# A change to a kernel

A Trainium2 kernel in raw Bass. Each change is traced through the code before it is run; then its result is given, and at the end why.

## The inputs

From the reference program:

~~~python
kernel_name = 'mk_adaln_d1_jaxref_r4_5ee368'
~~~

The reference program's inputs, by name, type and shape:

~~~text
L0_attn_x: float32 [4, 512, 512]
L0_attn_wq: float32 [512, 3072]
L0_attn_wkv_a: float32 [512, 192]
L0_attn_wkv_b: float32 [128, 4096]
L0_attn_wo: float32 [2048, 512]
L0_ffn_wa: float32 [512, 16]
L0_ffn_rg: float32 [16, 512, 256]
L0_ffn_rgb: float32 [16, 256]
L0_ffn_rw1: float32 [16, 512, 256]
L0_ffn_rb1: float32 [16, 256]
L0_ffn_rw2: float32 [16, 256, 512]
L0_ffn_rb2: float32 [16, 512]
L0_ffn_sg: float32 [2, 512, 256]
L0_ffn_sgb: float32 [2, 256]
L0_ffn_sw1: float32 [2, 512, 256]
L0_ffn_sb1: float32 [2, 256]
L0_ffn_sw2: float32 [2, 256, 512]
L0_ffn_sb2: float32 [2, 512]
L0_c: float32 [4, 512]
L0_wmod: float32 [512, 3072]
~~~

## The kernel

This version passes the check below. Parts that the changes do not touch are left out, as marked.

~~~python
from contextlib import ExitStack
import numpy as np
import concourse.bass as bass
from concourse import mybir
ALU = mybir.AluOpType
ACT = mybir.ActivationFunctionType
AX = mybir.AxisListType
F32 = mybir.dt.float32
F32R = mybir.dt.float32r
BF16 = mybir.dt.bfloat16
I32 = mybir.dt.int32
U32 = mybir.dt.uint32
B, S, D = 4, 512, 512
H, NOPE, ROPE, VD, LORA = 16, 128, 64, 128, 128
E, SH, F = 16, 2, 256
P = 128
DC = D // P
FC = F // P
TB = S // P
NT = B * TB
QD = NOPE + ROPE
KVD = NOPE + VD
SCALE = 1.0 / float(np.sqrt(NOPE + ROPE))
EPS = 1e-5
HALF = ROPE // 2
TOP = 2
PB = P
# ... lines 28 to 33 stand in the diff
    def after(self, ins):
        ins.then_inc(self.sem, 1)
        self.wait()
    def wait(self):
        self.n += 1
        self.eng.wait_ge(self.sem, self.base + self.n)
class Kernel:
    def __init__(self, nc, ctx, ins, out):
        self.nc, self.ctx, self.out = nc, ctx, out
        self.ins = ins
        self.sems = []
        d = lambda name, shape, dt: nc.dram_tensor(name, shape, dt, kind="Internal").ap()
        self.mod_d = d("mod_d", [B, VECS * D], F32)
# ... lines 47 to 49 left out
        self.kpe_d = d("kpe_d", [B, P, 2, S], F32)
        self.c_d = d("c_d", [B, P, TB, 2, P], F32)
        self.qpe_d = d("qpe_d", [B, H, P, S], F32)
        self.mhl_d = d("mhl_d", [H // 2, P, 2, 2, D], F32)
        self.w1s_d = d("w1s_d", [NE, P, DC, 2, 2 * F], F32)
        self.w2s_d = d("w2s_d", [NE, P, FC, 2, D], F32)
# ... lines 56 to 63 stand in the diff
    def ps(self, name, shape, dt, ctx):
        return ctx.enter_context(self.nc.psum_tensor(name, shape, dt))
    def sem(self, name):
        self.sems.append(self.nc.alloc_semaphore(name=name))
        return self.sems[-1]
# ... lines 69 to 74 left out
    last = None
# ... lines 76 to 78 left out
        last = nc.tensor.matmul(out, sl, mh, start=False, stop=n == len(pairs) - 1)
    return last
def stage_weights(K, N, modcol):
# ... lines 82 to 86 left out
    with ExitStack() as ctx:
        sb = lambda n, s, d: K.sb(n, s, d, ctx)
# ... lines 89 to 112 left out
        tr, ev_q, ev_k, mm = K.sem("w_tr"), K.sem("w_ev_q"), K.sem("w_ev_k"), K.sem("w_mm")
        hi_w, lo_w = K.sem("w_hi"), K.sem("w_lo")
        step_s = K.sem("w_step_s")
        K.x_in, K.t_in = K.sem("p_x_in"), K.sem("p_t_in")
# ... lines 117 to 274 left out
def stage_project(K, N, modcol):
    nc = K.nc
    NQ = H * ROPE
    NC = LORA + ROPE
# ... lines 279 to 281 left out
    with ExitStack() as ctx:
        sb = lambda n, s, d: K.sb(n, s, d, ctx)
# ... lines 284 to 294 left out
        qs = sb("p_qs", [P, 2, 4, S], F32R)
        x = N.x
        hf = N.acc[:, 0:2]
        cf = N.acc[:, 2]
        kr = N.acc[:, 3]
# ... lines 300 to 306 stand in the diff
        pq = K.ps("p_pq", [P, 2, 2, S], F32, ctx)
        w_in, wc_in, t_in, w_hi, w_lo = (K.sem("p_w_in"), K.sem("p_wc_in"), K.t_in, K.sem("p_w_hi"), K.sem("p_w_lo"))
        x_in, pch, dch = K.x_in, K.sem("p_pch"), K.sem("p_dch")
# ... lines 310 to 322 left out
        with nc.Block() as block:
            @block.sync
            def _(sp):
                def load_x(b):
                    sp.dma_start(x[:, :, :], K.ins["L0_attn_x"][bass.ds(b, 1)].rearrange("a (t p) n -> p (a t) n", p=P)).then_inc(x_in, 16)
                sp.dma_start(wcst[:, :, :], K.ins["L0_attn_wkv_a"].rearrange("(c p) n -> p c n", p=P)).then_inc(wc_in, 16)
# ... lines 329 to 365 left out
            def _(pool):
# ... lines 367 to 369 left out
                def add(b, g):
# ... lines 371 to 391 left out
            def _(act):
                def h_high(b, j, v, c):
                    act.wait_ge(x_t, b * DC + c + 1)
                    act.wait_ge(out_h[v], j * 16 + 16)
                    nc.scalar.activation(hT[:, v, c, 0], px[:, c % 2], ACT.Identity, bias=mc[:, v, 0, c:c + 1],
                                         scale=mc[:, v, 1, c:c + 1]).then_inc(h_hi, 1)
# ... lines 398 to 561 left out
class SecondNorm:
    def __init__(self, K, ctx):
        self.K = K
        sb = lambda n, s, d: K.sb(n, s, d, ctx)
# ... lines 566 to 573 stand in the diff
        self.ve = sb("n_ve", [P, TB], F32)
        self.rs = sb("n_rs", [P, TB], F32)
        self.half = sb("n_half", [P, TB], F32)
    def sems(self, pre):
        s = lambda n: self.K.sem(pre + n)
# ... lines 579 to 588 stand in the diff
            pool.dma_start(self.t[:, e], ins[e:e + 1, :].broadcast_to([P, D])).then_inc(self.loaded, 16)
        pool.wait_ge(self.loaded, 16 * SH)
        self.chain.after(nc.gpsimd.tensor_tensor(self.b2[:, :], self.t[:, 0], self.t[:, 1], ALU.add))
# ... lines 592 to 599 stand in the diff
        x, t, h = self.x, self.t, self.h
        size = 1 if freed is None else TB
        def tiles(out, a, b_, op, sem):
            for i in range(0, TB, size):
                ins = tt(out[:, i:i + size], a[:, i:i + size], b_(i), op)
                if sem is ch.sem:
                    ins.then_inc(sem, 1)
                    ch.n += 1
            if sem is ch.sem:
                pool.wait_ge(ch.sem, ch.base + ch.n)
            else:
                ins.then_inc(sem, 1)
        row = lambda v: lambda i: self.rows[:, v:v + 1].broadcast_to([P, size, D])
        tile_of = lambda src: lambda i: src[:, i:i + size]
        tiles(t, self.acc, row(0), ALU.mult, ch.sem)
        if freed is None:
            nc.gpsimd.memset(self.acc[:, :, :], 0.0).then_inc(self.acc_used, 1)
        else:
            pool.sem_inc(freed, 1)
# ... lines 619 to 621 left out
        for i in range(TB):
            nc.gpsimd.tensor_scalar(self.h[:, i], self.x[:, i], self.mv[:, i, 0:1], self.rs[:, i:i + 1],
                                    ALU.subtract, ALU.mult).then_inc(ch.sem, 1)
            ch.n += 1
        pool.wait_ge(ch.sem, ch.base + ch.n)
        tiles(h, h, row(2), ALU.mult, ch.sem)
        tiles(h, h, row(1), ALU.add, ch.sem)
        if ready is None:
            pool.dma_start(K.h2_d[b * S:(b + 1) * S].rearrange("(t p) n -> p t n", p=P), h[:, :, :]).then_inc(self.h2_out, 16)
        else:
            pool.sem_inc(ready, 1)
# ... lines 633 to 646 left out
def stage_attention(K, N):
# ... lines 648 to 654 left out
    with ExitStack() as ctx:
        sb = lambda n, s, d: K.sb(n, s, d, ctx)
# ... lines 657 to 683 left out
        c_in, landed, landed_c = K.sem("a_c_in"), K.sem("a_landed"), K.sem("a_landed_c")
# ... lines 685 to 700 left out
        def run(eng, pair, pause=None):
# ... lines 702 to 723 left out
        with nc.Block() as block:
            @block.sync
            def _(sp):
# ... lines 727 to 735 left out
                def raw(i, e, q, shared):
                    g_, w_, d_ = ("sg", "sw1", "sw2") if shared else ("rg", "rw1", "rw2")
                    one = bass.ds(e, 1)
                    row = slice(q * P, (q + 1) * P)
# ... lines 740 to 797 left out
            def _(pool):
# ... lines 799 to 810 left out
                pool.dma_start(pr[0], K.ins["c_const"][1]).then_inc(mask_in, 16)
                load_c(0)
                pool.wait_ge(h_in[0], 16)
                pool.sem_inc(landed_h, 1)
                pool.wait_ge(b_in[0], 32)
                pool.sem_inc(landed, 1)
                pool.wait_ge(c_in, 16)
                pool.sem_inc(landed_c, 1)
# ... lines 819 to 822 left out
                pool.sem_inc(landed_h, 1)
                pool.wait_ge(b_in[1], 32)
                pool.sem_inc(landed, 1)
# ... lines 826 to 832 stand in the diff
                    load_c(b)
                    if b + 1 < B:
# ... lines 835 to 838 left out
                    pool.sem_inc(landed_c, 1)
                    if b + 1 < B:
                        pool.wait_ge(h_in[(b + 1) % 2], 16 * ((b + 1) // 2 + 1))
                        pool.sem_inc(landed_h, 1)
                        pool.wait_ge(b_in[(b + 1) % 2], 32 * ((b + 1) // 2 + 1))
                        pool.sem_inc(landed, 1)
                    pool.wait_ge(ac, b * (PAIRS * TB) + TB)
                    pool.wait_ge(N.loaded, 16 * SH + 32 * b)
# ... lines 847 to 851 left out
                pool.wait_ge(N.loaded, 16 * SH + 32 * B)
            @block.scalar
            def _(act):
# ... lines 855 to 859 left out
                def q_high(g):
                    act.wait_ge(qp, g + 1)
                    nc.scalar.activation(qT[:, 0], psX[:, :], ACT.Copy, scale=SCALE).then_inc(q_hi, 1)
# ... lines 863 to 970 left out
            def _(pe):
# ... lines 972 to 1038 left out
                pe.sem_inc(ot, 1)
# ... lines 1040 to 1046 left out
def stage_ffn(K, N):
    nc = K.nc
    NU = SH * FC
    LAST = B - 1
    RS = 3
    XS = 4
    NA = 8
    NS = E + E * E + NBLK + P
    JL = NBLK // XS
    with ExitStack() as ctx:
        sb = lambda n, s, d, c=ctx: K.sb(n, s, d, c)
        w1 = sb("s_w1", [P, SH, DC, 2, 2 * F], F32R)
        w2 = sb("s_w2", [P, SH, FC, 2, D], F32R)
        ring1 = sb("s_ring1", [P, B, DC, 2, S], F32R)
        ring2 = sb("s_ring2", [P, RS, FC, 2, D], F32R)
        hT = ring1
        yT = ring2[:, 1:RS].rearrange("p r f s n -> p (r f) s n")
        got = ring1[:, 0:RS].rearrange("p r c s n -> p (r c s) n").bitcast(F32)
        ys = sb("s_y", [P, 2, D], F32)
        gbr = sb("s_gb", [P, D], F32)
        with ExitStack() as own:
# ... lines 1068 to 1074 stand in the diff
            bs = sb("s_bs", [P, 2, 2 * F], F32R, own)
# ... lines 1076 to 1101 stand in the diff
        tt = free[:, 5 * NT * E:5 * NT * E + E * E].rearrange("p (e f) -> p e f", f=E)
        cmp = free[:, 0:NBLK * E].rearrange("p (k e) -> p k e", e=E)
        yo = N.t[:, 0:2]
        y2 = N.t[:, 3].rearrange("p (u f) -> p u f", u=2)
# ... lines 1106 to 1111 stand in the diff
        po = K.ps("s_po", [P, 2, D], F32, ctx)
        px = K.ps("s_px", [P, S], F32, ctx)
        pl = K.ps("s_pl", [P, S], F32, ctx)
        pr, pn = pl[:, 0:NT * E], pl[:, NT * E:NT * E + E]
        py = pl[:, 0:FC * PB]
        pgf = pg[:, :, :, :].rearrange("p a b n -> p (a b) n")
        sem = lambda n: K.sem("s_" + n)
        many = lambda n, c: [K.sem(f"s_{n}{i}") for i in range(c)]
        hx_in, sw1_in, sw2_in, wa_in = many("hx_in", 2), many("sw1_in", SH), many("sw2_in", SH), sem("wa_in")
        gb_in, bt_in, bt_out, c_in, br_in = sem("gb_in"), sem("bt_in"), sem("bt_out"), sem("c_in"), sem("br_in")
        h3_ok, acc_free, base3 = sem("h3_ok"), sem("acc_free"), sem("base3")
        bias_t, bias_ok, wa_hi, wa_ok = sem("bias_t"), sem("bias_ok"), sem("wa_hi"), sem("wa_ok")
# ... lines 1124 to 1128 left out
        pos_ok, tab_ok = sem("pos_ok"), sem("tab_ok")
        xs_out = many("xs_out", B)
        pre_in, rw_in, landed = many("pre_in", RS), many("rw_in", RS), sem("landed")
# ... lines 1132 to 1140 stand in the diff
        spot = lambda c, b: po[:, 1] if b and c % 2 else (px[:, :] if b else pgf[:, c])
        def blocks(eng, step):
            for u in range(XS):
                step(0, u)
            with eng.Fori(1, JL - 1) as j:
                for u in range(XS):
                    step(j, u)
            for j in (JL - 1, JL):
                for u in range(XS):
                    if j * XS + u < NBLK:
                        step(j, u)
        def left(j, u, n):
            return not isinstance(j, int) or j * XS + u + n < NBLK
        def past(j, u, n):
            return not isinstance(j, int) or j * XS + u >= n
        tiles_m = [[], [0, 1], [2, 3], [4, 5]]
        tiles_t = [[6, 7], [8, 9], [10, 11], [12, 13]]
        tiles_e = [14, 15]
        with nc.Block() as block:
# ... lines 1160 to 1166 stand in the diff
                                     K.w1s_d[e].rearrange("p c s n -> p (c s n)")).then_inc(s1, 16)
                    if dst2 is not None:
                        sp.dma_start(dst2.rearrange("p f s n -> p (f s n)").bitcast(F32),
                                     K.w2s_d[e].rearrange("p f s n -> p (f s n)")).then_inc(s2, 16)
                def sums(b):
                    sp.dma_start(bt[:, :, :], K.base_d[b].rearrange("t p n -> p t n")).then_inc(bt_in, 16)
                def gbs(b):
                    sp.dma_start(gbr[:, :], K.mod_d[b:b + 1, 5 * D:6 * D].broadcast_to([P, D])).then_inc(gb_in, 16)
# ... lines 1175 to 1182 stand in the diff
                sp.dma_start(bst[SH:2 * SH], K.ins["L0_ffn_sb1"]).then_inc(wa_in, 16)
                weights(w1[:, 0], None, E, sw1_in[0], None)
                rows(1, 1)
                sp.wait_ge(x_t, DC)
                rows(2, 0)
                weights(w1[:, 1], None, E + 1, sw1_in[1], None)
                for e in range(SH):
                    weights(None, w2[:, e], E + e, None, sw2_in[e])
                gbs(0)
                sp.wait_ge(acc_free, 1)
                sums(0)
                sp.wait_ge(up, NU)
                weights(ring1[:, 0], ring2[:, 0], 0, pre_in[0], pre_in[0])
                sp.wait_ge(base3, 1)
                sp.dma_start(small, K.ins["c_small"].broadcast_to([P, NS])).then_inc(c_in, 16)
                sp.dma_start(row[:, 0:1], K.ins["c_row"]).then_inc(c_in, 16)
                sp.dma_start(trif, K.ins["c_const"][2]).then_inc(c_in, 16)
                for p in (0, 32):
                    for n, (name, o) in enumerate((("rgb", 0), ("rb1", F))):
                        sp.dma_start(braw[p:p + E, 0, o:o + F], K.ins["L0_ffn_" + name]).then_inc(br_in, 16)
                    sp.dma_start(braw[p:p + E, 1], K.ins["L0_ffn_rb2"]).then_inc(br_in, 16)
# ... lines 1204 to 1208 left out
                weights(ring1[:, 1], None, 1, pre_in[1], None)
                sp.wait_ge(xs_out[2], 16 * TB * TOP)
                rows(0, 0)
                keep(1)
                gbs(2)
                sp.wait_ge(bt_out, 32)
# ... lines 1215 to 1255 stand in the diff
                for i in range(NA):
                    sp.wait_ge(o_out[i], 16 * (NT // NA))
            @block.gpsimd
            def _(pool):
                N.chain = Chain(pool, N.pch)
                nc.gpsimd.memset(ones[:, :], 1.0).then_inc(zero, 1)
                N.steps(pool, LAST, 0, N.x[:, :, :], acc_free, h3_ok)
                pool.sem_inc(base3, 1)
                def spread(b, src):
                    for t in range(TB):
                        for k in range(TOP):
                            n = b * TB + t
                            pool.indirect_dma_start(out=K.xs_d, out_offset=bass.IndirectOffsetOnAxis(ap=pos[:, k, n:n + 1], axis=0),
                                                    in_=src[:, t], in_offset=None).then_inc(xs_out[b], 16)
                pool.wait_ge(pos_ok, 1)
                pool.wait_ge(hx_in[0], 32)
# ... lines 1272 to 1308 stand in the diff
                    act.wait_ge(x_t, turn(c, b) + 1)
                    nc.scalar.activation(hT[:, b, c, 0], spot(c, b), ACT.Copy).then_inc(h_hi, 1)
                def logits(b):
                    act.wait_ge(lg, b + 1)
                    src = px if b == LAST else po[:, 0]
                    nc.scalar.activation(lt[:, :], src[0:2 * E, :], ACT.Copy).then_inc(lt_ok, 1)
# ... lines 1315 to 1322 left out
                def y_high(b, m):
                    act.wait_ge(y_ok, b * NU + m + 1)
                    nc.scalar.activation(yT[:, m, 0], ys[:, m % 2], ACT.Copy).then_inc(y_hi, 1)
# ... lines 1326 to 1329 left out
                nc.scalar.activation(wa[:, :, 0:E], waf[:, :, :], ACT.Copy).then_inc(wa_hi, 1)
# ... lines 1331 to 1352 left out
                nc.scalar.activation(af, pl[:, 0:NT * E].rearrange("p (t e) -> p t e", e=E), ACT.Sigmoid).then_inc(sig, 1)
# ... lines 1354 to 1359 left out
                def one_hot(k, u):
                    nc.scalar.activation(oh[:, u], sel[:, bass.ds(k, 1)].broadcast_to([P, P]), ACT.Copy).then_inc(oh_ok, 1)
                def x_high(k, u):
                    act.wait_ge(tr, k + 1)
                    nc.scalar.activation(xT[:, u % 2, 0], px[:, :].rearrange("p (c n) -> p c n", c=DC), ACT.Copy).then_inc(x_hi, 1)
# ... lines 1365 to 1371 stand in the diff
                one_hot(1, 1)
                x_high(0, 0)
                def step(j, u):
                    k = j * XS + u
                    if left(j, u, 1):
                        if past(j, u, 1):
                            act.wait_ge(fo, k)
                        x_high(k + 1, u + 1)
                    if past(j, u, 2):
                        act.wait_ge(oo, k - 1)
                    if left(j, u, 2):
                        one_hot(k + 2, (u + 2) % XS)
                    act.wait_ge(fo, k + 1)
                    nc.scalar.activation(y2[:, u % 2], pg[:, u % 2, 0, 0:F], ACT.Gelu).then_inc(eg, 1)
                    act.wait_ge(et, k + 1)
                    if not past(j, u, 1):
# ... lines 1388 to 1406 stand in the diff
                under = lambda a: a.unsqueeze(1).broadcast_to([P, NT, E])
                tt_, v = nc.vector.tensor_tensor, nc.vector
                ch = Chain(dve, dch)
                def h_low(b, c):
                    dve.wait_ge(h_hi, turn(c, b) + 1)
                    tt_(hT[:, b, c, 1], spot(c, b), hT[:, b, c, 0].bitcast(F32), ALU.subtract).then_inc(h_lo, 1)
                def times(b, m):
# ... lines 1414 to 1416 left out
                    v.scalar_tensor_tensor(out=ys[:, m % 2], in0=pg[:, m % 2, 1], scalar=bT[:, m % FC, SH + m // FC:SH + m // FC + 1],
                                           in1=ys[:, m % 2], op0=ALU.add, op1=ALU.mult).then_inc(y_ok, 1)
                def y_low(b, m):
                    dve.wait_ge(y_hi, b * NU + m + 1)
                    tt_(yT[:, m, 1], ys[:, m % 2], yT[:, m, 0].bitcast(F32), ALU.subtract).then_inc(y_lo, 1)
                def update(b, t):
                    n = b * TB + t
                    dst, gb = (bt[:, t], gbr[:, :]) if b < LAST else (N.x[:, t], gb4[:, b])
                    if t == 0:
# ... lines 1426 to 1428 left out
                        else:
                            dve.wait_ge(g4_in, 16 * B)
                    dve.wait_ge(sh_o, n + 1)
                    tt_(ys[:, t % 2], po[:, t % 2], gb, ALU.mult).then_inc(so_ok, 1)
                    dve.wait_ge(so_ok, n + 1)
                    tt_(dst, dst, ys[:, t % 2], ALU.add).then_inc(base_ok, 1)
                def best(m, hot):
                    if hot is oh1:
                        dve.wait_ge(c_in, 48)
                        dve.wait_ge(sig, 1)
                        ch.after(v.tensor_copy(tri[:, :], trif))
                    ch.after(v.tensor_reduce(m[:, :], af, AX.X, ALU.max))
                    ch.after(tt_(t1, af, over(m[:, :]), ALU.is_equal))
# ... lines 1442 to 1447 stand in the diff
                                                        op0=ALU.mult, op1=ALU.add))
                    else:
                        tt_(mb[:, :, :], oh1, oh2, ALU.add).then_inc(mb_ok, 1)
                def bases():
                    dve.wait_ge(ranks, 1)
                    ch.after(v.tensor_scalar(cnti[:, 0], pn, 1.0, float(PB - 1), ALU.max, ALU.add))
# ... lines 1454 to 1456 left out
                    ch.after(v.tensor_reduce(first[:, :], tt, AX.X, ALU.add))
                    ch.after(v.tensor_scalar(base[:, :], first[:, :], float(PB), None, ALU.mult))
                    ch.after(tt_(rank, pr.rearrange("p (t e) -> p t e", e=E), under(base[:, :]), ALU.add))
                def places():
                    for k, hot in enumerate((oh1, oh2)):
# ... lines 1462 to 1488 stand in the diff
                for c in range(DC):
                    h_low(0, c)
                dve.wait_ge(wa_hi, 1)
                tt_(wa[:, :, E:2 * E], waf[:, :, :], wa[:, :, 0:E].bitcast(F32), ALU.subtract).then_inc(wa_ok, 1)
                dve.wait_ge(bias_t, 1)
                v.tensor_copy(bT[:, :, :], po[:, 0, 0:FC * 2 * SH].rearrange("p (f a) -> p f a", f=FC)).then_inc(bias_ok, 1)
# ... lines 1495 to 1509 left out
                h_low(LAST, 2)
                h_low(LAST, 3)
                for t in range(TB):
                    update(0, t)
                    if t == 1:
# ... lines 1515 to 1520 stand in the diff
                    if m == 0:
# ... lines 1522 to 1530 stand in the diff
                    times(2, m)
                    y_low(2, m)
                for b in range(B):
                    dve.wait_ge(xs_out[b], 16 * TB * TOP)
                v.memset(bs[:, :, :].bitcast(U32), 0).then_inc(bs_zero, 1)
                def x_low(k, u):
# ... lines 1537 to 1556 stand in the diff
                        x_low(k + 1, u + 1)
# ... lines 1558 to 1585 stand in the diff
                    y_low(LAST, m)
                    combine(tiles_m[m])
                for t in range(TB):
                    update(LAST, t)
                    combine(tiles_t[t])
                combine(tiles_e)
            @block.tensor
            def _(pe):
# ... lines 1594 to 1601 left out
                def router(b):
# ... lines 1603 to 1605 left out
                    dst = px[:, :] if b == LAST else po[:, 0]
# ... lines 1607 to 1707 left out
                def expert(k):
                    return pe.value_load(be1[0:1, bass.ds(k, 1)], min_val=1, max_val=E)
                def place(k):
                    return pe.value_load(slot[0:1, bass.ds(k, 1)], min_val=0, max_val=RS - 1)
# ... lines 1712 to 1735 left out
                def step(k, e, s, old):
                    j, u = k // XS, k % XS
                    if k + 1 < NBLK:
                        trans(k + 1, (k + 1) // XS, (k + 1) % XS)
                    ahead = gated(k, u, e, s)
                    if k >= 3:
                        pe.wait_ge(yo_ok, k - 2)
                    if k:
                        out(k - 1, (k - 1) % XS, old)
                    pe.wait_ge(em, k + 1)
                    for f in range(FC):
                        m = nc.tensor.transpose(py[:, f * PB:(f + 1) * PB], y2[:, u % 2, f * P:(f + 1) * P], K.ident[:, :])
                    m.then_inc(et, 1)
                    return ahead
# ... lines 1750 to 1769 left out
def program(nc, ins, out):
    with ExitStack() as ctx:
        K = Kernel(nc, ctx, ins, out)
        K_N = ExitStack()
        with K_N:
            N = SecondNorm(K, K_N)
# ... lines 1776 to 1784 left out
def constants():
# ... lines 1786 to 1794 left out
    small = np.concatenate([E - np.arange(E), (f < e).ravel(), np.arange(NBLK), np.arange(P)]).astype(np.float32)[None, :]
    row = np.arange(P, dtype=np.float32)[:, None]
    return {"c_rope": rope, "c_const": const, "c_small": small, "c_row": row}
def kernel(**inputs):
# ... lines 1799 to 1801 left out
    arrays, ins = {}, {}
    for name, a in [(n, inputs[n]) for n in _INS] + list(constants().items()):
        a = np.ascontiguousarray(a)
        arrays[f"in_{name}"] = a
        ins[name] = nc.dram_tensor(f"in_{name}", a.shape, mybir.dt.from_np(a.dtype), kind="ExternalInput").ap()
# ... lines 1807 to 1810 left out
~~~

## The check

Each version is built for the chip and then run in the instruction-level simulator with its race detector on. The run must end, and the outputs must be finite and agree with the reference within bounds. A version can fail by a data race, a semaphore race, a deadlock, NaN or inf, wrong values, a read of memory that it has not written, or a refusal by the build. The simulator fills memory that was never written with NaN and refuses most reads of bytes that still belong to an earlier tile. The race detector takes semaphore waits and drains, with what follows from them, as order. Queue order serves between TensorE's matmuls and transposes, except in the row-tile case below; on another engine it does not order a compute instruction's write after an earlier compute instruction's read, whatever the distance. It also counts as data races, when nothing orders them, two engines on one PSUM bank and 32-partition quadrant, reads included; two matmuls from different row tiles of one tiling mode into one bank and quadrant; and two Pool instructions in which different Q7 cores both read or both write the same 16 partitions, the cores being counted from each operand's start partition. A wait on an engine's compute instruction covers its earlier compute instructions. Most reads of SBUF or PSUM bytes last written under another tensor's name are refused, padding included.

## Change 1, to the kernel above

~~~diff
--- before.py
+++ after.py
@@ -28,6 +28,8 @@
 NBLK = (B * S * TOP - E) // PB + E
 NE = E + SH
 VECS = 6
+EXT = 5
+RW = D + EXT
 class Chain:
     def __init__(self, eng, sem, base=0):
         self.eng, self.sem, self.base, self.n = eng, sem, base, 0
@@ -56,8 +58,8 @@
         self.base_d = d("base_d", [B, TB, P, D], F32)
         self.sum_d = d("sum_d", [B, TB, P, D], F32)
         self.h2_d = d("h2_d", [B * S, D], F32)
-        self.xs_d = d("xs_d", [NBLK * PB, D], F32)
-        self.y_d = d("y_d", [NBLK * PB, D], F32)
+        self.xs_d = d("xs_d", [NBLK * PB, RW], F32)
+        self.r_d = d("r_d", [TOP * B * S + PB, D], F32)
         self.ident = self.sb("ident", [P, P], F32)
     def sb(self, name, shape, dt, ctx=None):
         return (ctx or self.ctx).enter_context(self.nc.sbuf_tensor(name, shape, dt))
@@ -300,7 +302,7 @@
         qc = N.t[:, :, :].rearrange("p (a b) n -> p a b n", a=2)
         qr = N.h[:, :, :].rearrange("p (a b) n -> p a b n", a=2)
         tab = N.rows
-        wcst = N.h[:, :, :].rearrange("p a n -> p (a n)")[:, 0:DC * NC].rearrange("p (c n) -> p c n", c=DC)
+        wcst = N.h_w[:, :, :].rearrange("p a n -> p (a n)")[:, 0:DC * NC].rearrange("p (c n) -> p c n", c=DC)
         wst = qs[:, :, :, :].bitcast(F32).rearrange("p a b n -> p (a b n)").rearrange("p (c n) -> p c n", c=DC)
         px = K.ps("p_px", [P, 2, S], F32, ctx)
         pc = K.ps("p_pc", [P, 2, S], F32, ctx)
@@ -566,8 +568,9 @@
         self.acc = sb("n_acc", [P, TB, D], F32)
         self.x = sb("n_x", [P, TB, D], F32)
         self.t = sb("n_t", [P, TB, D], F32)
-        self.h = sb("n_h", [P, TB, D], F32)
-        self.rows = sb("n_rows", [P, 4, D], F32)
+        self.h_w = sb("n_h", [P, TB, RW], F32)
+        self.rows_w = sb("n_rows", [P, 4, RW], F32)
+        self.h, self.rows = self.h_w[:, :, 0:D], self.rows_w[:, :, 0:D]
         self.b2 = sb("n_b2", [P, D], F32)
         self.st = sb("n_st", [P, TB, 6], F32)
         self.mv = sb("n_mv", [P, TB, 2], F32)
@@ -579,10 +582,16 @@
         self.loaded, self.pch, self.dch, self.step = s("n_loaded"), s("n_pch"), s("n_dch"), s("n_step")
         self.acc_used, self.x1_ok, self.var_ok = s("n_acc_used"), s("n_x1_ok"), s("n_var_ok")
         self.h2_out, self.base_out, self.xs_zero = s("n_h2_out"), s("n_base_out"), s("n_xs_zero")
+        self.named = s("n_named")
     def prepare(self, pool):
         nc, ins = self.K.nc, self.K.ins["L0_ffn_sb2"]
         self.chain = Chain(pool, self.pch)
-        self.chain.after(nc.gpsimd.memset(self.h[:, :, :], 0.0))
+        self.chain.after(nc.gpsimd.memset(self.h_w[:, :, :], 0.0))
+        for t in range(TB):
+            pool.dma_start(self.h_w[:, t, D:D + 1], self.K.ins["c_row"]).then_inc(self.named, 16)
+        self.chain.after(nc.gpsimd.memset(self.h_w[:, :, D + 1:D + 3], -1.0))
+        pool.wait_ge(self.named, 16 * TB)
+        self.chain.after(nc.gpsimd.tensor_scalar(self.h_w[:, :, D:D + 1], self.h_w[:, :, D:D + 1], float(TOP * B * S), None, ALU.add))
         nc.gpsimd.memset(self.acc[:, :, :], 0.0).then_inc(self.acc_used, 1)
         self.chain.after(nc.gpsimd.memset(self.half[:, :], -0.5))
         for e in range(SH):
@@ -592,8 +601,8 @@
     def load(self, pool, b):
         K = self.K
         pool.dma_start(self.x[:, :, :], K.ins["L0_attn_x"][b].rearrange("(t p) n -> p t n", p=P)).then_inc(self.loaded, 16)
-        pool.dma_start(self.rows[:, :, :].rearrange("p v n -> p (v n)"),
-                       K.mod_d[b:b + 1, 2 * D:6 * D].broadcast_to([P, 4 * D])).then_inc(self.loaded, 16)
+        pool.dma_start(self.rows[:, :, :], K.mod_d[b:b + 1, 2 * D:6 * D].broadcast_to([P, 4 * D]).rearrange("p (v n) -> p v n", v=4)
+                       ).then_inc(self.loaded, 16)
     def steps(self, pool, b, n, base, freed=None, ready=None):
         K, nc, tt = self.K, self.K.nc, self.K.nc.gpsimd.tensor_tensor
         ch = self.chain
@@ -826,7 +835,7 @@
                 for r in range(0, NBLK, TB):
                     n = min(TB, NBLK - r)
                     pool.wait_ge(pv, 4 + r // TB)
-                    pool.dma_start(K.xs_d[r * P:(r + n) * P].rearrange("(t p) n -> p t n", p=P), N.h[:, 0:n]).then_inc(N.xs_zero, 16)
+                    pool.dma_start(K.xs_d[r * P:(r + n) * P].rearrange("(t p) n -> p t n", p=P), N.h_w[:, 0:n]).then_inc(N.xs_zero, 16)
                 pool.wait_ge(N.xs_zero, 16 * (-(-NBLK // TB)))
                 for b in range(1, B):
                     pool.wait_ge(pv, H * b)
@@ -1068,7 +1077,7 @@
             lt = sb("s_lt", [2 * E, S], F32, own)
         oh = sb("s_oh", [P, XS, P], F32R)
         with ExitStack() as own:
-            hx = sb("s_hx", [P, 2, TB, D], F32, own)
+            hx = sb("s_hx", [P, 2, TB, RW], F32, own)
         with ExitStack() as own:
             xT = sb("s_xT", [P, 2, 2, DC, PB], F32R, own)
             eT = sb("s_eT", [P, 2, 2, FC, PB], F32R, own)
@@ -1076,26 +1085,28 @@
         at = sb("s_at", [P, NA, D], F32)
         bst = lt[0:2 * SH, 0:F]
         bT = sb("s_bT", [P, FC, 2 * SH], F32)
-        waf = sb("s_waf", [P, DC, E], F32)
+        waf = at[:, 0, 0:DC * E].rearrange("p (c e) -> p c e", e=E)
         wa = sb("s_wa", [P, DC, P], F32R)
         two = sb("s_two", [2 * E, E], F32)
-        wt = sb("s_wt", [P, TOP, NT], F32)
+        ext = sb("s_ext", [P, NT, EXT], F32)
+        own_w, dest = sb("s_own_w", [P, XS, 2], F32), sb("s_dest", [P, XS], I32)
         pos = sb("s_pos", [P, TOP, NT], I32)
         be1, slot = sb("s_be1", [P, NBLK], I32), sb("s_slot", [P, NBLK], I32)
         lead = sb("s_lead", [P, E], I32)
         sel = sb("s_sel", [P, NBLK], F32)
-        row = sb("s_row", [P, 2], F32)
+        row = sb("s_row", [P, 3], F32)
         tri, ones = sb("s_tri", [P, P], BF16), sb("s_ones", [P, P], BF16)
         mb = sb("s_mb", [P, NT, E], BF16)
         m1, m2, mt = sb("s_m1", [P, NT], F32), sb("s_m2", [P, NT], F32), sb("s_mt", [P, NT], F32)
         cnti = sb("s_cnti", [P, 2, E], I32)
-        nb, first, base = sb("s_nb", [P, E], F32), sb("s_first", [P, E], F32), sb("s_base", [P, E], F32)
-        bef = sb("s_bef", [P, 2, NBLK], F32)
+        nb, first, base = sb("s_nb", [P, E], F32), sb("s_first", [P, E], F32), N.t[:, 3, S - E:S]
+        mine, lap = sb("s_mine", [P, NBLK], F32), N.t[:, 3, 0:NBLK]
+        hit = sb("s_hit", [P, 1], F32)
         bt = N.acc
         small = N.rows[:, 0, 0:NS]
         trif = N.rows[:, 1, 0:P]
         braw = N.rows[0:48, 2:4]
-        xg = N.rows
+        xg = N.rows_w
         free = N.t[:, :, :].rearrange("p t n -> p (t n)")
         wide = lambda n: free[:, n * NT * E:(n + 1) * NT * E].rearrange("p (t e) -> p t e", e=E)
         af, oh1, oh2, t1, rank = (wide(n) for n in range(5))
@@ -1106,6 +1117,7 @@
         rev = small[:, 0:E]
         before = small[:, E:E + E * E].rearrange("p (e f) -> p e f", f=E)
         blk = small[:, E + E * E:E + E * E + NBLK]
+        count = small[:, NS - P:NS]
         gb4 = N.h
         total = [N.acc, N.t, N.rows, N.x]
         pg = K.ps("s_pg", [P, 2, 2, S], F32, ctx)
@@ -1132,9 +1144,10 @@
         x_in, tr, x_hi, x_lo = many("x_in", XS), sem("tr"), sem("x_hi"), sem("x_lo")
         bs_zero, bs_hi, bs_ok, oh_ok = sem("bs_zero"), sem("bs_hi"), sem("bs_ok"), sem("oh_ok")
         fo, eg, em, et, e_hi, e_lo = sem("fo"), sem("eg"), sem("em"), sem("et"), sem("e_hi"), sem("e_lo")
-        step_e, step_p = sem("step_e"), sem("step_p")
+        step_e, step_p, step_q = sem("step_e"), sem("step_p"), sem("step_q")
         oo, yo_ok, y_out = sem("oo"), sem("yo_ok"), many("y_out", 2)
-        r_in, s_in, g4_in = many("r_in", NT), many("s_in", LAST), sem("g4_in")
+        r_in, s_in, g4_in = many("r_in", B), many("s_in", LAST), sem("g4_in")
+        ext_ok, meta_ok, mch = sem("ext_ok"), sem("meta_ok"), sem("mch")
         a_ok, cch, o_ok, o_out = sem("a_ok"), sem("cch"), sem("o_ok"), many("o_out", NA)
         N.sems("s_")
         turn = lambda c, b: b * DC + c
@@ -1160,7 +1173,7 @@
             @block.sync
             def _(sp):
                 def rows(b, s):
-                    sp.dma_start(hx[:, s], K.h2_d[b * S:(b + 1) * S].rearrange("(t p) n -> p t n", p=P)).then_inc(hx_in[s], 16)
+                    sp.dma_start(hx[:, s, :, 0:D], K.h2_d[b * S:(b + 1) * S].rearrange("(t p) n -> p t n", p=P)).then_inc(hx_in[s], 16)
                 def weights(dst1, dst2, e, s1, s2):
                     if dst1 is not None:
                         sp.dma_start(dst1.rearrange("p c s n -> p (c s n)").bitcast(F32),
@@ -1175,8 +1188,6 @@
                 def keep(b):
                     sp.wait_ge(base_ok, b * TB + TB)
                     sp.dma_start(K.sum_d[b].rearrange("t p n -> p t n"), bt[:, :, :]).then_inc(bt_out, 16)
-                def load_x(k, u):
-                    sp.dma_start(xg[:, u], K.xs_d[bass.ds(k * PB, PB), :]).then_inc(x_in[u], 16)
                 rows(0, 0)
                 sp.dma_start(waf[:, :, :], K.ins["L0_ffn_wa"].rearrange("(c p) e -> p c e", p=P)).then_inc(wa_in, 16)
                 sp.dma_start(bst[0:SH], K.ins["L0_ffn_sgb"]).then_inc(wa_in, 16)
@@ -1215,41 +1226,49 @@
                 sums(2)
                 sp.wait_ge(up, 3 * NU)
                 weights(ring1[:, 2], None, 2, pre_in[2], None)
-                for b in range(B):
-                    sp.wait_ge(xs_out[b], 16 * TB * TOP)
-                sp.wait_ge(tab_ok, 1)
-                load_x(0, 0)
-                load_x(1, 1)
-                sp.wait_ge(bs_ok, 1)
-                load_x(2, 2)
-                load_x(3, 3)
+                sp.wait_ge(xs_out[LAST], 16 * TB * TOP)
                 for b in range(B):
                     sp.dma_start(gb4[:, b], K.mod_d[b:b + 1, 5 * D:6 * D].broadcast_to([P, D])).then_inc(g4_in, 16)
                 sp.wait_ge(sh_o, LAST * TB)
                 for e in (1, 2):
                     weights(None, ring2[:, e], e, None, pre_in[e])
                 keep(2)
-                def store(k, v):
-                    sp.wait_ge(yo_ok, k + 1)
-                    sp.dma_start(K.y_d[bass.ds(k * PB, PB), :], yo[:, v]).then_inc(y_out[v], 16)
-                def step(j, u):
-                    k = j * XS + u
-                    if left(j, u, XS):
-                        sp.wait_ge(tr, k + 1)
-                        load_x(k + XS, u)
-                    if past(j, u, 1):
-                        store(k - 1, (u + 1) % 2)
-                blocks(sp, step)
+                for e in range(RS):
+                    sp.wait_ge(pre_in[e], 32)
+                    sp.sem_inc(landed, 1)
+                sp.wait_ge(tab_ok, 1)
+                sp.sem_inc(step_p, 1)
+                def expert(e, i, s):
+                    sp.wait_ge(oo, sp.value_load(lead[0:1, bass.ds(e - 2, 1)], min_val=1, max_val=NBLK))
+                    sp.sem_inc(step_p, 1)
+                    sp.dma_start(ring1[:, s].rearrange("p c s n -> p (c s n)").bitcast(F32),
+                                 K.w1s_d[bass.ds(e, 1)].rearrange("a p c s n -> (a p) (c s n)")).then_inc(rw_in[s], 16)
+                    sp.dma_start(ring2[:, s].rearrange("p f s n -> p (f s n)").bitcast(F32),
+                                 K.w2s_d[bass.ds(e, 1)].rearrange("a p f s n -> (a p) (f s n)")).then_inc(rw_in[s], 16)
+                    sp.wait_ge(rw_in[s], i * 32)
+                    sp.sem_inc(landed, 1)
+                with sp.Fori(1, E // RS) as i:
+                    for s in range(RS):
+                        expert(i * RS + s, i, s)
+                for e in range(E // RS * RS, E):
+                    expert(e, e // RS, e % RS)
                 def load_sum(b):
                     sp.dma_start(total[b][:, :, :], K.sum_d[b].rearrange("t p n -> p t n")).then_inc(s_in[b], 16)
-                store(NBLK - 1, (NBLK - 1) % 2)
                 sp.wait_ge(bt_out, 16 * LAST)
                 load_sum(0)
-                sp.wait_ge(tr, NBLK)
+                for v in range(2):
+                    sp.wait_ge(y_out[v], 16 * ((NBLK - v + 1) // 2))
+                def load_r(b):
+                    for k in range(TOP):
+                        o, n = (k * B + b) * S, (b % RS * TOP + k) * TB
+                        sp.dma_start(got[:, n:n + TB], K.r_d[o:o + S].rearrange("(t p) n -> p t n", p=P)).then_inc(r_in[b], 16)
+                load_r(0)
+                load_sum(1)
+                load_r(1)
                 load_sum(2)
-                for v in range(2):
-                    sp.wait_ge(y_out[v], 16 * ((NBLK - v + 1) // 2) + 16)
-                load_sum(1)
+                load_r(2)
+                sp.wait_ge(a_ok, TB)
+                load_r(LAST)
                 for t in range(NT):
                     sp.wait_ge(o_ok, t + 1)
                     sp.dma_start(K.out[t // TB, (t % TB) * P:(t % TB + 1) * P, :], at[:, t % NA]).then_inc(o_out[t % NA], 16)
@@ -1272,37 +1291,44 @@
                 spread(2, hx[:, 0])
                 pool.wait_ge(hx_in[1], 16)
                 spread(1, hx[:, 1])
-                spread(LAST, N.h)
+                spread(LAST, N.h_w)
                 pool.wait_ge(hx_in[0], 48)
+                pool.wait_ge(ext_ok, 1)
                 spread(0, hx[:, 0])
-                for e in range(RS):
-                    pool.wait_ge(pre_in[e], 32)
-                    pool.sem_inc(landed, 1)
+                for b in range(B):
+                    pool.wait_ge(xs_out[b], 16 * TB * TOP)
                 pool.wait_ge(tab_ok, 1)
-                def expert(e, i, s):
-                    pool.wait_ge(oo, pool.value_load(lead[0:1, bass.ds(e - 2, 1)], min_val=1, max_val=NBLK))
-                    pool.sem_inc(step_p, 1)
-                    pool.dma_start(ring1[:, s].rearrange("p c s n -> p (c s n)").bitcast(F32),
-                                   K.w1s_d[bass.ds(e, 1)].rearrange("a p c s n -> (a p) (c s n)")).then_inc(rw_in[s], 16)
-                    pool.dma_start(ring2[:, s].rearrange("p f s n -> p (f s n)").bitcast(F32),
-                                   K.w2s_d[bass.ds(e, 1)].rearrange("a p f s n -> (a p) (f s n)")).then_inc(rw_in[s], 16)
-                    pool.wait_ge(rw_in[s], i * 32)
-                    pool.sem_inc(landed, 1)
-                with pool.Fori(1, E // RS) as i:
-                    for s in range(RS):
-                        expert(i * RS + s, i, s)
-                for e in range(E // RS * RS, E):
-                    expert(e, e // RS, e % RS)
-                for v in range(2):
-                    pool.wait_ge(y_out[v], 16 * ((NBLK - v + 1) // 2) + 16)
+                def load_x(k, u):
+                    pool.dma_start(xg[:, u], K.xs_d[bass.ds(k * PB, PB), :]).then_inc(x_in[u], 16)
+                def place(v, u):
+                    pool.indirect_dma_start(out=K.r_d, out_offset=bass.IndirectOffsetOnAxis(ap=dest[:, u:u + 1], axis=0),
+                                            in_=yo[:, v], in_offset=None).then_inc(y_out[v], 16)
+                load_x(0, 0)
+                load_x(1, 1)
+                pool.wait_ge(bs_ok, 1)
+                load_x(2, 2)
+                load_x(3, 3)
+                def step(j, u):
+                    k = j * XS + u
+                    if left(j, u, XS):
+                        pool.wait_ge(meta_ok, k + 1)
+                        pool.sem_inc(step_q, 1)
+                        load_x(k + XS, u)
+                    if past(j, u, 1):
+                        pool.wait_ge(yo_ok, k)
+                        pool.sem_inc(step_q, 1)
+                        place((u + 1) % 2, (u + 3) % XS)
+                blocks(pool, step)
+                pool.wait_ge(yo_ok, NBLK)
+                place((NBLK - 1) % 2, (NBLK - 1) % XS)
                 for t in range(NT):
-                    n = t % (RS * XS)
-                    if t >= RS * XS:
-                        pool.wait_ge(o_ok, t - RS * XS + 1)
-                    for k in range(TOP):
-                        pool.indirect_dma_start(out=got[:, n * TOP + k], out_offset=None, in_=K.y_d,
-                                                in_offset=bass.IndirectOffsetOnAxis(ap=pos[:, k, t:t + 1], axis=0)
-                                                ).then_inc(r_in[t], 16)
+                    b, i = t // TB, t % TB
+                    n = b % RS * TOP * TB + i
+                    if i == 0:
+                        pool.wait_ge(r_in[b], 32)
+                    if t >= NA:
+                        pool.wait_ge(o_out[t % NA], 16)
+                    nc.gpsimd.tensor_tensor(at[:, t % NA], got[:, n], got[:, n + TB], ALU.add).then_inc(a_ok, 1)
             @block.scalar
             def _(act):
                 def h_high(b, c):
@@ -1365,7 +1391,7 @@
                 act.wait_ge(bs_zero, 1)
                 act.wait_ge(br_in, 96)
                 nc.scalar.activation(bs[0:E], braw[0:E], ACT.Copy)
-                nc.scalar.activation(eT[32:32 + E].rearrange("p u s f n -> p (u s f n)"), braw[32:32 + E].rearrange("p a n -> p (a n)"),
+                nc.scalar.activation(eT[32:32 + E].rearrange("p u s f n -> p u (s f n)"), braw[32:32 + E],
                                      ACT.Copy).then_inc(bs_hi, 1)
                 act.wait_ge(tab_ok, 1)
                 one_hot(0, 0)
@@ -1388,19 +1414,10 @@
                         act.wait_ge(bs_ok, 1)
                     nc.scalar.activation(eT[:, u % 2, 0], py.rearrange("p (f n) -> p f n", f=FC), ACT.Copy).then_inc(e_hi, 1)
                 blocks(act, step)
-                def scaled(t):
-                    act.wait_ge(r_in[t], 32)
-                    if t >= NA:
-                        act.wait_ge(o_out[t % NA], 16)
-                    nc.scalar.activation(at[:, t % NA], got[:, t % (RS * XS) * TOP], ACT.Copy, scale=wt[:, 0, t:t + 1]).then_inc(a_ok, 1)
                 act.wait_ge(oo, NBLK)
                 for m in range(NU):
                     gelu(LAST, m)
                     y_high(LAST, m)
-                    for t in tiles_m[m]:
-                        scaled(t)
-                for t in sum(tiles_t, []) + tiles_e:
-                    scaled(t)
             @block.vector
             def _(dve):
                 over = lambda a: a.unsqueeze(2).broadcast_to([P, NT, E])
@@ -1442,6 +1459,7 @@
                     ch.after(tt_(t1, t1, under(rev), ALU.mult))
                     ch.after(v.tensor_reduce(mt[:, :], t1, AX.X, ALU.max))
                     ch.after(tt_(hot, t1, over(mt[:, :]), ALU.is_equal))
+                    ch.after(v.tensor_scalar(ext[:, :, 1 if hot is oh1 else 2], mt[:, :], -1.0, float(E), ALU.mult, ALU.add))
                     if hot is oh1:
                         flat = lambda a: a.rearrange("p t e -> p (t e)")
                         ch.after(v.scalar_tensor_tensor(out=flat(af), in0=flat(hot), scalar=-2.0, in1=flat(af),
@@ -1462,27 +1480,34 @@
                         ch.after(tt_(t1, rank, hot, ALU.mult))
                         ch.after(v.tensor_reduce(mt[:, :], t1, AX.X, ALU.add))
                         ch.after(v.tensor_copy(pos[:, k], mt[:, :]))
+                    for b, dst in ((2, hx[:, 0]), (1, hx[:, 1]), (LAST, N.h_w)):
+                        label(b, dst)
                     dve.sem_inc(pos_ok, 1)
+                def label(b, dst):
+                    ch.after(v.tensor_copy(dst[:, :, D:D + EXT], ext[:, b * TB:(b + 1) * TB]))
                 def shares():
                     ch.after(tt_(mt[:, :], m1[:, :], m2[:, :], ALU.add))
                     ch.after(v.reciprocal(mt[:, :], mt[:, :]))
-                    ch.after(tt_(wt[:, 0], m1[:, :], mt[:, :], ALU.mult))
-                    ch.after(tt_(wt[:, 1], m2[:, :], mt[:, :], ALU.mult))
+                    ch.after(tt_(ext[:, :, 3], m1[:, :], mt[:, :], ALU.mult))
+                    ch.after(tt_(ext[:, :, 4], m2[:, :], mt[:, :], ALU.mult))
+                    ch.after(v.tensor_scalar(row[:, 2:3], row[:, 0:1], float(B * S), None, ALU.add))
+                    ch.after(v.tensor_scalar(ext[:, :, 0], count[:, 0:NT], float(P), row[:, 2:3], ALU.mult, ALU.add))
+                def spans():
                     ch.after(v.tensor_copy(lead[:, :], first[:, :]))
                     ch.after(tt_(first[:, :], first[:, :], nb[:, :], ALU.add))
                     ch.after(tt_(cmp, first[:, :].unsqueeze(1).broadcast_to([P, NBLK, E]),
                                  blk.unsqueeze(2).broadcast_to([P, NBLK, E]), ALU.is_le))
                 def tables():
-                    ch.after(v.tensor_reduce(bef[:, 0], cmp, AX.X, ALU.add))
-                    ch.after(v.tensor_reduce(bef[:, 1], cmp[:, :, RS - 1::RS], AX.X, ALU.add))
-                    ch.after(v.tensor_scalar(bef[:, 0], bef[:, 0], float(E - 1), None, ALU.min))
-                    ch.after(v.tensor_scalar(be1[:, :], bef[:, 0], 1.0, None, ALU.add))
-                    ch.after(v.scalar_tensor_tensor(out=slot[:, :], in0=bef[:, 1], scalar=-float(RS), in1=bef[:, 0],
+                    ch.after(v.tensor_reduce(mine[:, :], cmp, AX.X, ALU.add))
+                    ch.after(v.tensor_reduce(lap, cmp[:, :, RS - 1::RS], AX.X, ALU.add))
+                    ch.after(v.tensor_scalar(mine[:, :], mine[:, :], float(E - 1), None, ALU.min))
+                    ch.after(v.tensor_scalar(be1[:, :], mine[:, :], 1.0, None, ALU.add))
+                    ch.after(v.scalar_tensor_tensor(out=slot[:, :], in0=lap, scalar=-float(RS), in1=mine[:, :],
                                                     op0=ALU.mult, op1=ALU.add))
                     ch.after(v.tensor_scalar(row[:, 1:2], row[:, 0:1], -32.0, None, ALU.add))
                     ch.after(v.memset(sel[64:P], 0.0))
-                    ch.after(v.tensor_scalar(sel[0:32], bef[0:32, 0], row[0:32, 0:1], None, ALU.is_equal))
-                    ch.after(v.tensor_scalar(sel[32:64], bef[32:64, 0], row[32:64, 1:2], None, ALU.is_equal))
+                    ch.after(v.tensor_scalar(sel[0:32], mine[0:32], row[0:32, 0:1], None, ALU.is_equal))
+                    ch.after(v.tensor_scalar(sel[32:64], mine[32:64], row[32:64, 1:2], None, ALU.is_equal))
                     dve.sem_inc(tab_ok, 1)
                 v.memset(wa[:, :, 2 * E:P].bitcast(U32), 0).then_inc(wa_zero, 1)
                 tt_(two[:, :], K.ident[0:2 * E, 0:E], K.ident[0:2 * E, E:2 * E], ALU.add)
@@ -1515,6 +1540,7 @@
                         best(m1, oh1)
                     elif t == 2:
                         best(m2, oh2)
+                        shares()
                 for m in range(NU):
                     times(1, m)
                     y_low(1, m)
@@ -1522,9 +1548,13 @@
                         bases()
                         places()
                     elif m == 2:
-                        shares()
+                        spans()
                     elif m == 3:
                         tables()
+                        dve.wait_ge(xs_out[2], 16 * TB * TOP)
+                        dve.wait_ge(hx_in[0], 48)
+                        label(0, hx[:, 0])
+                        dve.sem_inc(ext_ok, 1)
                 for t in range(TB):
                     update(1, t)
                 for m in range(NU):
@@ -1537,20 +1567,31 @@
                     dve.wait_ge(x_hi, k + 1)
                     tt_(xT[:, u % 2, 1], px[:, :].rearrange("p (c n) -> p c n", c=DC), xT[:, u % 2, 0].bitcast(F32),
                         ALU.subtract).then_inc(x_lo, 1)
-                def rows(k, j, u):
+                def meta(k, u):
+                    own_e = mine[:, bass.ds(k, 1)]
+                    e1, e2, w1_, w2_ = (xg[:, u, D + i:D + i + 1] for i in range(1, 5))
+                    at_, own = xg[:, u, D:D + 1], own_w[:, u]
+                    v.tensor_scalar(own[:, 0:1], e1, own_e, w1_, ALU.is_equal, ALU.mult).then_inc(mch, 1)
+                    v.tensor_scalar(own[:, 1:2], e1, own_e, -float(B * S), ALU.is_equal, ALU.mult).then_inc(mch, 1)
+                    v.tensor_scalar(hit[:, 0:1], e2, own_e, w2_, ALU.is_equal, ALU.mult).then_inc(mch, 1)
+                    dve.wait_ge(mch, k * 4 + 3)
+                    tt_(own[:, 0:1], own[:, 0:1], hit[:, 0:1], ALU.add).then_inc(mch, 1)
+                    tt_(dest[:, u:u + 1], own[:, 1:2], at_, ALU.add).then_inc(meta_ok, 1)
+                def rows(k, j, u, fresh):
                     dve.wait_ge(oo, k + 1)
-                    dve.wait_ge(y_out[u % 2], j)
-                    v.tensor_copy(yo[:, u % 2], po[:, u % 2]).then_inc(yo_ok, 1)
+                    dve.wait_ge(meta_ok, k + 1)
+                    if not fresh:
+                        dve.wait_ge(y_out[u % 2], j)
+                    v.tensor_scalar(yo[:, u % 2], po[:, u % 2], own_w[:, u % XS, 0:1], None, ALU.mult).then_inc(yo_ok, 1)
                 for t in range(TB):
                     update(2, t)
                     if t == 0:
                         dve.wait_ge(bs_hi, 1)
-                        tt_(bs[32:32 + E].rearrange("p a n -> p (a n)"), braw[32:32 + E].rearrange("p a n -> p (a n)"),
-                            eT[32:32 + E].rearrange("p u s f n -> p (u s f n)").bitcast(F32), ALU.subtract).then_inc(bs_ok, 1)
+                        tt_(bs[32:32 + E], braw[32:32 + E],
+                            eT[32:32 + E].rearrange("p u s f n -> p u (s f n)").bitcast(F32), ALU.subtract).then_inc(bs_ok, 1)
                     if t == 2:
                         x_low(0, 0)
-                for u in range(2):
-                    dve.sem_inc(y_out[u], 16)
+                        meta(0, 0)
                 def step(j, u):
                     k = j * XS + u
                     if left(j, u, 1):
@@ -1558,28 +1599,26 @@
                     dve.wait_ge(eg, k + 1)
                     tt_(y2[:, u % 2], pg[:, u % 2, 0, F:2 * F], y2[:, u % 2], ALU.mult).then_inc(em, 1)
                     if past(j, u, 1):
-                        rows(k - 1, (j * 2 + (u - 1) // 2) * 16 + 16, u + 1)
+                        rows(k - 1, (j * 2 + (u - 1) // 2) * 16, (u + 3) % XS, not past(j, u, 3))
                     dve.wait_ge(e_hi, k + 1)
                     tt_(eT[:, u % 2, 1], py.rearrange("p (f n) -> p f n", f=FC), eT[:, u % 2, 0].bitcast(F32),
                         ALU.subtract).then_inc(e_lo, 1)
+                    if left(j, u, 1):
+                        meta(k + 1, (u + 1) % XS)
                 blocks(dve, step)
-                rows(NBLK - 1, (NBLK - 1) // 2 * 16 + 16, NBLK - 1)
+                rows(NBLK - 1, (NBLK - 1) // 2 * 16, (NBLK - 1) % XS, False)
                 done = [0]
                 def combine(ts):
                     n = done[0]
                     for i, t in enumerate(ts):
                         dve.wait_ge(a_ok, t + 1)
-                        v.scalar_tensor_tensor(out=at[:, t % NA], in0=got[:, t % (RS * XS) * TOP + 1], scalar=wt[:, 1, t:t + 1],
-                                               in1=at[:, t % NA], op0=ALU.mult, op1=ALU.add).then_inc(cch, 1)
+                        tt_(at[:, t % NA], at[:, t % NA], gb4[:, t // TB], ALU.mult).then_inc(cch, 1)
                     for i, t in enumerate(ts):
                         dve.wait_ge(cch, n + i + 1)
-                        tt_(at[:, t % NA], at[:, t % NA], gb4[:, t // TB], ALU.mult).then_inc(cch, 1)
-                    for i, t in enumerate(ts):
-                        dve.wait_ge(cch, n + len(ts) + i + 1)
                         if t // TB < LAST:
                             dve.wait_ge(s_in[t // TB], 16)
                         tt_(at[:, t % NA], at[:, t % NA], total[t // TB][:, t % TB], ALU.add).then_inc(o_ok, 1)
-                    done[0] = n + 2 * len(ts)
+                    done[0] = n + len(ts)
                 dve.wait_ge(g4_in, 16 * B)
                 for m in range(NU):
                     times(LAST, m)
~~~

### Trace

1. The diff in order.
- Constants: EXT=5, RW=517. `xs_d` rows widen to 517; `y_d` gives way to `r_d` of 4096+128 rows.
- `wcst` moves to a flat view of `N.h_w`.
- SecondNorm: `h_w` and `rows_w` are 517 wide, with `h` and `rows` as their 512-column views. `prepare` fills the default labels; `named` is new.
- `load` of rows is unflattened; the zero store uses `N.h_w`.
- FFN buffers: `hx` becomes [P,2,4,517]; `waf` moves into `at[:, 0, 0:64]`. `ext`, `own_w`, `dest`, `mine` and `hit` are new. `base` and `lap` move into `N.t`, and `xg` becomes `rows_w`.
- Semaphores: `step_q`, `ext_ok`, `meta_ok` and `mch` are new; `r_in` shrinks to B.
- sync: takes the expert weight loads and the result loads. Pool: takes x loads, scatters and sums. Activation: loses `scaled`. Vector: gains labels, `meta` and the weighted `rows`; `combine` shrinks.

2. Sizes: NBLK = (4096-16)//128+16 = 31+16 = 47, JL = 11, NS = 16+256+47+128 = 447, which fits in 512. The default label is `c_row` + 4096, with -1, -1, 0, 0 after it. A real first choice gives dest = (n+2048)-2048 = n. A second choice gives 2048+n, and a padding row gives 4096+p. All lie inside the 4224 rows of `r_d` and are unique within one scatter. In `prepare`, the DMAs follow a chain wait on the memset, and `named` reaches 64 before the add. This closes.

3. Does every x row carry its label? Batches 2, 1 and 3 are labelled in `places` before `pos_ok`. Batch 0 is labelled after `xs_out[2]` reaches 128 and `hx_in[0]` reaches 48, then `ext_ok` is raised. Pool waits for it before `spread(0, ...)`. The waits close the labels.

4. Pool block loop. First trips: at k=0, Pool waits `meta_ok` 1, then loads block 4 into slot 0. `meta(1)` follows the `e_lo` of step 0. Place of k-1 waits `yo_ok` k. In `rows(k-1)`, `meta_ok` covers `own_w` and `dest`. For k-1 = 0 and 1 there is no `y_out` wait (`fresh`, u=1,2 at j=0). For k-1 = 2 (u=3) the value is (0*2+1)*16 = 16 on `y_out[0]`, raised by place 0. A middle trip, j=5 u=0, k-1=19, gives (10+(-1)//2)*16 = 144 on `y_out[1]`; blocks 1,3,..,17 are 9 scatters, so 144. The last, block 46, gives 23*16 = 368; blocks 0..44 are 23 scatters. These counts agree.

5. Does slot u reload before all readers finish? Pool's `meta_ok` k+1 is raised by Vector. `meta(k+1)` stands after `x_low(k+1)`, which depends on x_hi and so on `tr` k+2, the transposes of that block. The transposes of the slot are covered. `dest` slot reuse is four blocks later; `meta(k+1)` at step k writes slot (k+1)%4, last scattered as block k-3. Its predecessor `rows(k-1)` waited for block k-3's scatter on the same `y_out` parity. That wait closes it.

6. Buffer placement. `hx` is allocated under its own ExitStack and released. Next `xT` (8192 B), `eT` (4096 B) and `bs` (4096 B) are allocated and released, together 16384. Then comes `at = sb("s_at", [P, NA, D], F32)`, 8*512*4 = 16384. The old `hx` was 2*4*512*4 = 16384. Is the memory really reused? Summing the printed tiles gives 32768+16384+65536+24576+4096+2048 (`w1`, `w2`, rings, `ys`, `gbr`) = 145408. Then `acc`, `x`, `t` add 24576, `h_w` and `rows_w` 16544, `b2` 2048, small N tiles 176, `ident` 512: 189264. `oh` adds 2048, `at` 16384, `wa` 2048: 209744. The small tiles add 2928, giving 212672. The Trainium skill's SBUF page gives about 208 KiB usable, 212992. A separate 16544 for `hx` could not fit, so `at` and `hx` share their bytes.

7. What does the moved `waf` touch? It is `at[:, 0, 0:DC * E]`, the first 256 bytes per partition of `at`. With a common base these are `hx[:, 0, 0, 0:64]`. With a common top they start 160 bytes into `hx`, and are still inside `hx[:, 0, 0]`. The sync queue issues `rows(0, 0)`, a write to `hx[:, 0, :, 0:D]`, and directly after it `sp.dma_start(waf[:, :, :], ...)`. No wait stands between the two. The Trainium skill's DMA page states that two DMAs on one queue are not ordered and that only a completion semaphore orders them. In the old code `waf` had its own 256 bytes, so the pair was disjoint. Now it is two unordered writes to the same bytes.

8. Could a later reader still be clean? The h rows of batch 0 are transposed after `hx_in[0]`, while `waf` is read by `nc.scalar.activation(wa[:, :, 0:E], waf[:, :, :], ...)` after `wa_in`. Both sets of bytes are live at once: the activation stands after the first `h_high` work. Whichever write lands last, one reader meets the other tensor's bytes. The values or the byte ownership are therefore wrong as well.

9. The growth of `hx` by 160 bytes has a second effect. It now exceeds the 16384 of `at`, so it reaches into what follows: `bT` is 64 bytes, then `wa`. With a common base, `hx[:, 1, 3, 477:517]` lies over `bT` and the first 96 bytes of `wa`. `rows(1, 1)` writes part of these, and the writes of `wa` (`wa_hi`) and `bT` (`bias_ok`) have no printed wait on `hx_in[1]`. This depends on the packing direction and padding; the clash of step 7 does not.

10. The remaining places. Vector's `row[:, 2:3]` and `count` are read before `tab_ok`, and Pool overwrites row 0 of `rows_w` only after it. `lap` and `base` in `N.t[:, 3]` are used before `y2`, and `cmp` ends at 47*16 = 752, short of element 1536. `load_r(LAST)` reuses slots 0..7 of `got` after `a_ok` 4, which covers batch 0's sums. `at` reuse in Pool waits `o_out`. No fault appears here.

11. The new routing counts hold. The deciding access is the `waf` load into bytes that `rows(0, 0)` is still filling, on every schedule and at the very start of the FFN stage. The unordered write pair is met before any wrong read, so a data race is the forecast, with a foreign-tensor read as the next candidate.

Verdict before the run: it fails with a data race (chance of passing: 5 in 100).

### Result

The version failed with a data race.

~~~text
RaceCondition: Single-core race (core 0)
WRITE(s_at) without proper synchronization with prior op WRITE(s_hx) that updates s_hx_in0 to 16, but this WRITE only waited on s_hx_in0 >= 0 since its last clear or decrement (16 increments before that are not counted). Both are SDMA packets (numbered per (queue, engine) ring, over the whole run, in the order their producers registered them): prior is packets on HWDGE queue of SP (qSPDynamicHW) engines 0,1,2,3,4,5,6,7,8,9,10,11,12,13,14,15 (#693 on engine 0); current is packets on HWDGE queue of SP (qSPDynamicHW) engines 0,1,2,3,4,5,6,7,8,9,10,11,12,13,14,15 (#694 on engine 0): same ring (eng [cut]
Prior Instruction I-7017 :  SP DMACopy out=[dt.float32@s_hx_set:[[4136, 128], [517, 4], [1, 512]]] in=[dt.float32@h2_d_set:[[512, 128], [65536, 4], [1, 512]]] queue=qSPDynamicHW mode=Copy oob_is_err=True cce_op=AluOpType.bypass single_packet=False ant_dge_precooked=True  update:S[s_hx_in0]+=16
Current Instruction I-7018 :  SP DMACopy out=[dt.float32@s_at_set:[[4096, 128], [16, 4], [1, 16]]] in=[dt.float32@in_L0_ffn_wa_set:[[16, 128], [2048, 4], [1, 16]]] queue=qSPDynamicHW mode=Copy oob_is_err=True cce_op=AluOpType.bypass single_packet=False ant_dge_precooked=True  update:S[s_wa_in]+=16
~~~

## Trying a fix

Step 7 found it: I-7017 is `rows(0, 0)` writing `s_hx`, and I-7018 is the `waf` load writing `s_at`, packets #693 and #694 on engine 0. Step 9's tail overlap on `bT` and `wa` is mended too. The message is cut after "same ring".

~~~diff
--- before.py
+++ after.py
@@ -1083,11 +1083,11 @@
             eT = sb("s_eT", [P, 2, 2, FC, PB], F32R, own)
             bs = sb("s_bs", [P, 2, 2 * F], F32R, own)
-        at = sb("s_at", [P, NA, D], F32)
+        at = sb("s_at", [P, NA, RW], F32)[:, :, 0:D]
         bst = lt[0:2 * SH, 0:F]
         bT = sb("s_bT", [P, FC, 2 * SH], F32)
-        waf = at[:, 0, 0:DC * E].rearrange("p (c e) -> p c e", e=E)
+        ext = sb("s_ext", [P, NT, EXT], F32)
+        waf = ext[:, :, :].rearrange("p t i -> p (t i)")[:, 0:DC * E].rearrange("p (c e) -> p c e", e=E)
         wa = sb("s_wa", [P, DC, P], F32R)
         two = sb("s_two", [2 * E, E], F32)
-        ext = sb("s_ext", [P, NT, EXT], F32)
         own_w, dest = sb("s_own_w", [P, XS, 2], F32), sb("s_dest", [P, XS], I32)
         pos = sb("s_pos", [P, TOP, NT], I32)
@@ -1098,5 +1098,6 @@
         tri, ones = sb("s_tri", [P, P], BF16), sb("s_ones", [P, P], BF16)
         mb = sb("s_mb", [P, NT, E], BF16)
-        m1, m2, mt = sb("s_m1", [P, NT], F32), sb("s_m2", [P, NT], F32), sb("s_mt", [P, NT], F32)
+        m1, m2 = N.t[:, 3, S - 3 * E:S - 2 * E], N.t[:, 3, S - 2 * E:S - E]
+        mt = sb("s_mt", [P, NT], F32)
         cnti = sb("s_cnti", [P, 2, E], I32)
         nb, first, base = sb("s_nb", [P, E], F32), sb("s_first", [P, E], F32), N.t[:, 3, S - E:S]
~~~

`waf` takes 64 of the 80 words of `ext`. Vector's `wa_hi` wait and its first `ch.after` order both `waf` reads before `best` writes `ext`. `at` grows to 16544 bytes, the size of `hx`, so `bT` and `wa` lie clear. Moving `m1` and `m2` into unused words of `N.t[:, 3]` returns 128 of the added 160 bytes. Space should hold; a hidden fault in the queue exchange, whose Tensor lines are left out, is the main risk. Chance of passing: 62 in 100.

The patched version failed with a data race.

~~~text
RaceCondition: Single-core race (core 0)
WRITE(r_d) without proper synchronization with prior op WRITE(r_d) that updates s_y_out1 to 320, but this WRITE only waited on s_y_out1 >= 304 since its last clear or decrement (512 increments before that are not counted). Both are SDMA packets (numbered per (queue, engine) ring, over the whole run, in the order their producers registered them): prior is packet #171 on SWDGE queue 0 (qPoolDynamic) engine 8; current is packet #173 on SWDGE queue 0 (qPoolDynamic) engine 8: same ring (engine 8), but no packet from #171 up to (not including) #173 carries DMB or WB, and a bit on the later packet it [cut]
[cut]
~~~

### A second try, on top of the first

The first fault is gone: the run passes the early loads, and a fault it hid now shows. 320 on `s_y_out1` is its 20th scatter, block 39. Before block 40's scatter, the last `y_out[1]` wait in that chain is the one in `rows(39)`, 19*16 = 304; `rows(40)` waits on `y_out[0]`. So block 39 is prior and block 40 current; #172 between them is likely `load_x(45)`. Every padding row p goes to 4096+p of `r_d`, whatever its block, so neighbouring blocks with padding write one row. The label add in `prepare` set this off; step 2 checked one scatter only. The message is cut after "later packet it". Padding needs separate rows. The label is the place: `h_w` column t always fills blocks with index t modulo 4.

~~~diff
--- before.py
+++ after.py
@@ -60,5 +60,5 @@
         self.h2_d = d("h2_d", [B * S, D], F32)
         self.xs_d = d("xs_d", [NBLK * PB, RW], F32)
-        self.r_d = d("r_d", [TOP * B * S + PB, D], F32)
+        self.r_d = d("r_d", [TOP * B * S + TB * PB, D], F32)
         self.ident = self.sb("ident", [P, P], F32)
     def sb(self, name, shape, dt, ctx=None):
@@ -592,5 +592,6 @@
         self.chain.after(nc.gpsimd.memset(self.h_w[:, :, D + 1:D + 3], -1.0))
         pool.wait_ge(self.named, 16 * TB)
-        self.chain.after(nc.gpsimd.tensor_scalar(self.h_w[:, :, D:D + 1], self.h_w[:, :, D:D + 1], float(TOP * B * S), None, ALU.add))
+        for t in range(TB):
+            self.chain.after(nc.gpsimd.tensor_scalar(self.h_w[:, t, D:D + 1], self.h_w[:, t, D:D + 1], float(TOP * B * S + t * P), None, ALU.add))
         nc.gpsimd.memset(self.acc[:, :, :], 0.0).then_inc(self.acc_used, 1)
         self.chain.after(nc.gpsimd.memset(self.half[:, :], -0.5))
~~~

Padding in four consecutive blocks now goes to rows 4096 to 4607, 128 per block, inside 4608. Block k+4 reuses the rows of block k, but `rows(k + 4)` waits for the scatter of block k+2 and all before it on the same parity. Real destinations stay unique. SBUF does not grow. Three more chain steps in `prepare` are counted by `Chain`; a left-out fixed count, or a later fault in the result loads, is the remaining risk. Chance of passing: 80 in 100.

The patched version passed the check.

The pass confirms both repairs together; it was not run on a chip. They cure the two races by placement and add no wait between the racing DMAs; the label loop adds three chain waits in `prepare`. The price is 160 bytes in `at` and 384 rows in `r_d`. No run tested alone the larger `at`, or the move of `m1` and `m2`, which was made for space. The "unused words" are free only after `N.steps` has finished with `N.t` and until `y2` fills `N.t[:, 3]`. "likely `load_x(45)`" rests on printed lines.

## Why change 1 failed

One rule decides both faults. By the Trainium skill's DMA page, descriptors of one queue start in order but their writes may finish out of order; a completion semaphore is what orders them. Before the change `waf` was a tile of its own, so the two loads met on no bytes.

The same rule holds between two scatters on the Pool queue: a later write into a row needs a wait or an explicit drain that covers the earlier scatter, or the rows must differ. Before the change `y_d` gave each block its own 128 rows, so no two stores shared one.

A chip can be harmed by the first fault: nothing fixes which write lands last, and the bytes are needed both as batch 0 rows and as router weights. In the second, the shared rows lie from 4096 up, while `load_r` reads rows 0 to 4095, so no result takes its value from them, and the second repair removes a race that could not change the outputs.

The trace in hindsight. Step 7 decided it; step 6 supplied the shared bytes. Step 9 is false in "`bT` is 64 bytes" and "the first 96 bytes of `wa`": FC * 2 * SH is 8 values, 32 bytes, so under its packing 128 of the 160 excess bytes reach `wa`. Step 6's small tiles are then 2896, not "2928", and the total is 212640. Step 9's second overlap follows from the sizes under that packing, but no message showed it; the patched version makes `at` as large as `hx`. Step 2 tested the padding rows "unique within one scatter", and step 4 counted scatters per parity; neither compared neighbouring blocks, where the second run found a race. Step 10's "No fault appears here" holds for the places it lists, but the step passed over `r_d`. Step 8 leans on left-out Activation and Tensor lines, and its "Whichever write lands last, one reader meets the other tensor's bytes" does not follow: a reader may finish before the later write lands.

To carry over. When a small tile becomes a view of a tile that reuses a released tile's bytes, list every DMA into both names and look for a completion wait between them; one queue gives none. Compare the sizes of the sharing tiles again when one grows. When a scatter has padding rows, compare its destinations with those of every earlier scatter that no completion wait covers.
